# A change to a kernel

A Trainium2 kernel in Tile. Each change is traced through the code before it is run; then its result is given, and at the end why.

## The inputs

From the reference program:

~~~python
kernel_name = 'mk_perceiver_d4_seqx_r4_ac1f24'
~~~

The reference program's inputs, by name, type and shape:

~~~text
x: float32 [16, 64, 256]
ctx_768: float32 [16, 1024, 192]
mask_BxS2_bk0: bool [16, 1024]
L0_xattn_Wq: float32 [256, 256]
L0_xattn_Wk: float32 [256, 192]
L0_xattn_Wv: float32 [256, 192]
L0_xattn_Wo: float32 [256, 256]
L0_attn_ln_w: float32 [256]
L0_attn_ln_b: float32 [256]
L0_attn_in_proj_w: float32 [1288, 256]
L0_attn_conv_w: float32 [768, 4]
L0_attn_conv_b: float32 [768]
L0_attn_dt_bias: float32 [8]
L0_attn_A_log: float32 [8]
L0_attn_D: float32 [8]
L0_attn_norm_w: float32 [512]
L0_attn_out_proj_w: float32 [256, 512]
L0_ffn_gate_w: float32 [8, 256]
L0_ffn_up_w: float32 [8, 256, 256]
L0_ffn_up_b: float32 [8, 256]
L0_ffn_down_w: float32 [8, 256, 256]
L0_ffn_down_b: float32 [8, 256]
L0_ffn_sh_up_w: float32 [256, 256]
L0_ffn_sh_up_b: float32 [256]
L0_ffn_sh_down_w: float32 [256, 256]
L0_ffn_sh_down_b: float32 [256]
L1_xattn_Wq: float32 [256, 512]
L1_xattn_Wk: float32 [192, 512]
L1_xattn_Wv: float32 [192, 512]
L1_xattn_Wo: float32 [512, 256]
L1_xattn_bo: float32 [256]
L1_attn_norm_w: float32 [256]
L1_attn_in_proj_w: float32 [1024, 256]
L1_attn_in_proj_b: float32 [1024]
L1_attn_conv_w: float32 [512, 512, 4]
L1_attn_conv_b: float32 [512]
L1_attn_out_proj_w: float32 [256, 512]
L1_attn_out_proj_b: float32 [256]
L1_attn_A_log: float32 [512, 16]
L1_attn_D_param: float32 [512]
L1_attn_dt: float32 [512]
L1_attn_B_param: float32 [512, 16]
L1_attn_C_param: float32 [512, 16]
L1_ffn_gate_w: float32 [8, 256]
L1_ffn_w1: float32 [8, 256, 1024]
L1_ffn_b1: float32 [8, 1024]
L1_ffn_w2: float32 [8, 1024, 256]
L1_ffn_b2: float32 [8, 256]
L2_xattn_Wq: float32 [256, 512]
L2_xattn_Wk: float32 [192, 512]
L2_xattn_Wv: float32 [192, 512]
L2_xattn_Wo: float32 [512, 256]
L2_xattn_bo: float32 [256]
L2_attn_in_proj_w: float32 [1024, 256]
L2_attn_conv_w: float32 [512, 1, 4]
L2_attn_conv_b: float32 [512]
L2_attn_x_proj_w: float32 [48, 512]
L2_attn_dt_proj_w: float32 [512, 16]
L2_attn_dt_proj_b: float32 [512]
L2_attn_A_log: float32 [512, 16]
L2_attn_D: float32 [512]
L2_attn_norm_w: float32 [512]
L2_attn_out_proj_w: float32 [256, 512]
L2_ffn_gate_w: float32 [8, 256]
L2_ffn_correction_bias: float32 [8]
L2_ffn_Wg: float32 [8, 256, 128]
L2_ffn_Wu: float32 [8, 256, 128]
L2_ffn_Wd: float32 [8, 128, 256]
L2_ffn_Wg_s: float32 [256, 128]
L2_ffn_Wu_s: float32 [256, 128]
L2_ffn_Wd_s: float32 [128, 256]
L3_xattn_ln_x_g: float32 [192]
L3_xattn_ln_x_b: float32 [192]
L3_xattn_ln_l_g: float32 [256]
L3_xattn_ln_l_b: float32 [256]
L3_xattn_qn_g: float32 [64]
L3_xattn_kn_g: float32 [64]
L3_xattn_Wq: float32 [256, 256]
L3_xattn_Wkv: float32 [512, 192]
L3_xattn_Wlkv: float32 [512, 256]
L3_xattn_Wo: float32 [256, 256]
L3_xattn_bo: float32 [256]
L3_attn_Wq: float32 [256, 256]
L3_attn_Wk: float32 [256, 256]
L3_attn_Wv: float32 [256, 256]
L3_attn_Wo: float32 [256, 256]
L3_ffn_wg: float32 [256, 8]
L3_ffn_w1: float32 [8, 256, 1024]
L3_ffn_b1: float32 [8, 1024]
L3_ffn_w2: float32 [8, 1024, 256]
L3_ffn_b2: float32 [8, 256]
~~~

## The kernel

This version passes the check below. Parts that the changes do not touch are left out, as marked.

~~~python
from contextlib import ExitStack
import concourse.bass as bass
import concourse.tile as tile
from concourse import bass_utils, mybir
from concourse._compat import with_exitstack
from concourse.masks import make_identity
F32 = mybir.dt.float32
U8 = mybir.dt.uint8
AF = mybir.ActivationFunctionType
ALU = mybir.AluOpType
AX = mybir.AxisListType
PSUM = bass.MemoryType.PSUM
P = 128
B, TQ, D = 16, 64, 256
N = B * TQ
NT = N // P
S, C = 1024, 192
C1 = C - P
NKC = S // P
# ... lines 20 to 34 left out
    ("L3_xattn_ln_x_g", 2), ("L3_xattn_ln_x_b", 2), ("L3_xattn_ln_l_g", 2), ("L3_xattn_ln_l_b", 2),
    ("L3_xattn_qn_g", 1), ("L3_xattn_kn_g", 1),
    ("L3_ffn_b1", 64),
)
ROWS = Table(
    ("L0_ffn_sh_down_b", D), ("L1_xattn_bo", D), ("L1_attn_out_proj_b", D), ("L2_xattn_bo", D), ("L3_xattn_bo", D)
)
BCS = Table(("L0_attn_dt_bias", 8), ("L0_attn_A_log", 8), ("L0_attn_D", 8), ("L2_ffn_correction_bias", 8))
def bc(ap, axis, n):
    ap = ap.unsqueeze(axis)
    shape = list(ap.shape)
    shape[axis] = n
    return ap.to_broadcast(shape)
# ... lines 48 to 53 stand in the diff
        self.wpool = ctx.enter_context(tc.tile_pool(name="w", bufs=5))
        self.small = ctx.enter_context(tc.tile_pool(name="small", bufs=2))
        self.ident = self.const.tile([P, P], F32, name="ident")
        make_identity(nc, self.ident)
        self.ones = self.const.tile([P, P], F32, name="ones")
        nc.vector.memset(self.ones, 1.0)
        self.mhalf = self.const.tile([P, 64], F32, name="mhalf")
        nc.vector.memset(self.mhalf, -0.5)
        self.pcol = self.const.tile([P, COLS.n], F32, name="pcol")
        nc.scalar.dma_start(out=self.pcol, in_=a["pcol"])
        self.prow = self.const.tile([1, ROWS.n], F32, name="prow")
        nc.scalar.dma_start(out=self.prow, in_=a["prow"])
# ... lines 66 to 70 left out
        self.X = self.resid.tile([P, NT, D], F32, name="X")
        self.xn = self.resid.tile([P, NT, D], F32, name="xn")
        self.xnT = self.resid.tile([P, 2, N], F32, name="xnT")
    def make_masks(self):
        nc, const = self.nc, self.const
        self.leq = const.tile([P, P], F32, name="leq")
        nc.gpsimd.affine_select(
            out=self.leq, in_=self.ones, pattern=[[1, P]], compare_op=ALU.is_ge, fill=0.0, base=0, channel_multiplier=-1
        )
        self.gts = const.tile([P, P], F32, name="gts")
        nc.gpsimd.affine_select(
            out=self.gts, in_=self.ones, pattern=[[-1, P]], compare_op=ALU.is_gt, fill=0.0, base=0, channel_multiplier=1
# ... lines 83 to 87 left out
        nc.gpsimd.affine_select(
            out=self.lt8,
            in_=self.ones[:, 0:64].rearrange("p (e j) -> p e j", j=8),
# ... lines 91 to 97 left out
        lo, hi = COLS.at[name]
        return self.pcol[:p, lo + i : lo + i + n]
    def cols(self, name):
        lo, hi = COLS.at[name]
        return self.pcol[:, lo:hi]
    def row(self, name):
        lo, hi = ROWS.at[name]
        return self.prow[:, lo:hi]
    def bcast(self, name):
        lo, hi = BCS.at[name]
        return self.pbc[:, lo:hi]
    def w(self, src, shape, name):
# ... lines 110 to 117 stand in the diff
        else:
            self.nc.scalar.copy(out, in_)
    def rsqrt(self, out, in_, scale, eps, n):
        nc = self.nc
        t = self.small.tile([P, 64], F32, tag="rs", name="rs")
        p = out.shape[0]
        nc.gpsimd.tensor_scalar(t[:p, :n], in_, scale, eps, ALU.mult, ALU.add)
        nc.gpsimd.tensor_tensor(out, t[:p, :n], self.mhalf[:p, :n], ALU.pow)
    def layernorm(self, dst, src, eps=1e-5):
        nc = self.nc
        st = self.small.tile([P, NT, 6], F32, tag="st", name="st")
        mv = self.small.tile([P, NT, 2], F32, tag="mv", name="mv")
# ... lines 130 to 138 left out
    def to_T(self, dst, src, pool, tag, w=None, b=None):
        for g in range(2):
            for c in range(2):
                ps = pool.tile([P, 512], F32, tag=tag, name="psT")
                for k in range(4):
                    self.nc.tensor.transpose(
                        ps[:, k * P : (k + 1) * P], src[:, 4 * g + k, c * P : (c + 1) * P], self.ident
                    )
                out = dst[:, c, g * 512 : (g + 1) * 512]
                if w is None:
                    self.copy(c, out, ps)
                elif b is None:
# ... lines 151 to 153 left out
    def xattn_pools(self, es, L):
        tc = self.tc
        return (
            es.enter_context(tc.tile_pool(name=f"{L}one", bufs=1)),
            es.enter_context(tc.tile_pool(name=f"{L}two", bufs=2)),
            es.enter_context(tc.tile_pool(name=f"{L}thr", bufs=3)),
            es.enter_context(tc.tile_pool(name=f"{L}ps_s", bufs=2, space=PSUM)),
            es.enter_context(tc.tile_pool(name=f"{L}ps_t", bufs=2, space=PSUM)),
            es.enter_context(tc.tile_pool(name=f"{L}ps_o", bufs=1, space=PSUM)),
        )
    def load_ctxT(self, pool, b):
        cT = pool.tile([P, S + 512], F32, tag="cT", name="cT")
        self.nc.sync.dma_start(out=cT, in_=self.a["ctxT"][b])
        return cT[:, :S], cT[:, S:]
    def scores_exp(self, ps, pr, sm):
        nc = self.nc
        nm = self.small.tile([P, 1], F32, tag="nm", name="nm", bufs=4)
        nc.vector.tensor_reduce(nm, ps, AX.X, ALU.max, negate=True)
        nc.scalar.activation(pr, ps, AF.Exp, bias=nm, accum_out=sm)
    def transpose_keys(self, dst, pr, pool):
        for jh in range(2):
# ... lines 175 to 181 stand in the diff
        H = 16
        wq = self.w(a[f"{L}_Wq"].rearrange("(k p) n -> p k n", p=P), [P, 2, D], "wq")
        wk = self.w(a[f"{L}_Wk"].rearrange("(k p) n -> p k n", p=P), [P, 2, D], "wk")
        wv = self.w(a[f"{L}_Wv"].rearrange("(k p) n -> p k n", p=P), [P, 2, D], "wv")
        wo = self.w(a[f"{L}_Wo"].rearrange("(k p) n -> p k n", p=P), [P, 4, D], "wo")
        with ExitStack() as es:
            one, two, thr, ps_s, ps_t, ps_o = self.xattn_pools(es, L)
            own = one.tile([P, 2], F32, name="own")
            nc.vector.tensor_reduce(
                own, self.ident.rearrange("p (g h d) -> p h g d", h=2, d=16), AX.XY, ALU.add
            )
            nc.vector.tensor_scalar(own, own, 0.25, None, ALU.mult)
            eye2 = one.tile([P, TQ], F32, name="eye2")
            nc.gpsimd.tensor_tensor(eye2, self.ident[:, :TQ], self.ident[:, TQ:], ALU.add)
            spread = one.tile([P, 2, P], F32, name="spread")
            nc.gpsimd.memset(spread, 0.0)
            for e in range(2):
                for h in range(2):
                    c0 = 32 * (2 * e + h)
                    nc.gpsimd.memset(spread[64 * h : 64 * h + 64, e, c0 : c0 + 32], 1.0)
            vs = []
            for i in range(2):
                v = one.tile([P, NKC, H, 32], F32, name=f"v{i}")
                nc.gpsimd.memset(v, 0.0)
                vs.append(v)
            self.layernorm(self.xn, self.X)
            self.to_T(self.xnT, self.xn, ps_t, "t")
            qb = one.tile([P, 2, B, 2, TQ], F32, name="qb")
            for g in range(2):
                for m in range(2):
                    ps = ps_s.tile([P, 1024], F32, tag="s", name="psq")
                    for k in range(2):
                        self.mm(
                            ps[:, :512],
                            wq[:, k, m * P : (m + 1) * P],
                            self.xnT[:, k, g * 512 : (g + 1) * 512],
# ... lines 218 to 221 left out
                    bs = slice(g * 8, g * 8 + 8)
                    nc.vector.tensor_scalar(qb[:, m, bs, 0, :], src, own[:, 0:1], None, ALU.mult)
                    nc.scalar.mul(qb[:, m, bs, 1, :], src, own[:, 1:2])
            oT = None
            for b in range(B):
                c0, c1 = self.load_ctxT(two, b)
                kT = two.tile([P, 2, S], F32, tag="kT", name="kT")
                for m in range(2):
                    ps = ps_s.tile([P, S], F32, tag="s", name="psk")
                    ms = slice(m * P, (m + 1) * P)
                    for n in range(2):
                        cols = slice(n * 512, (n + 1) * 512)
                        self.mm(ps[:, cols], wk[:, 0, ms], c0[:, cols], True, False)
                    for n in range(2):
                        cols, rows = slice(n * 512, (n + 1) * 512), slice(n * 64, (n + 1) * 64)
                        self.mm(ps[:, cols], wk[rows, 1, ms], c1[rows, :], False, True)
                    nc.scalar.copy(kT[:, m, :], ps)
                v = vs[b % 2]
                for jh in range(2):
                    ps = ps_s.tile([P, 2, 2, D], F32, tag="s", name="psv")
                    for n in range(2):
                        for i in range(2):
                            j = 4 * n + 2 * jh + i
                            self.mm(ps[:, n, i], c0[:, j * P : (j + 1) * P], wv[:, 0, :], i == 0, False)
                    for i in range(2):
                        for n in range(2):
                            rows = slice(n * 64, (n + 1) * 64)
                            jj = 2 * jh + i
                            self.mm(
                                ps[:, n, i], c1[rows, jj * P : (jj + 1) * P], wv[rows, 1, :], False, i == 1
# ... lines 252 to 257 left out
                sums = two.tile([P, 2, 4], F32, tag="sums", name="sums")
                o = ps_o.tile([P, 4, TQ], F32, tag="o", name="o")
                for c in range(4):
                    pT = thr.tile([P, NKC, 2, P], F32, tag="pT", name="pT")
                    pss = [ps_s.tile([P, S], F32, tag="s", name="pss") for _ in range(2)]
                    m = c // 2
                    for n in range(2):
                        cols = slice(n * 512, (n + 1) * 512)
                        for e in range(2):
                            r = ((2 * c + e) % 4) * 32
                            ql = qb[r : r + 32, m, b].rearrange("p h q -> p (h q)")
                            self.mm(pss[e][:, cols], ql, kT[r : r + 32, m, cols])
                    for e in range(2):
                        pr = thr.tile([P, S], F32, tag="pr", name="pr")
                        self.scores_exp(pss[e], pr, sums[:, e, c : c + 1])
                        self.transpose_keys(pT[:, :, e, :], pr, ps_t)
                    for j in range(NKC):
                        for h in range(4):
                            self.mm(
                                o[32 * h : 32 * h + 32, c, :],
                                v[:, j, 4 * c + h, :],
                                pT[:, j, h // 2, (h % 2) * TQ : (h % 2 + 1) * TQ],
                                j == 0,
                                j == NKC - 1,
                            )
                ri = two.tile([P, 2, 4], F32, tag="ri", name="ri")
                nc.vector.reciprocal(ri, sums)
                rd = two.tile([P, 2, 4, TQ], F32, tag="rd", name="rd")
                nc.gpsimd.tensor_tensor(
                    rd.rearrange("p e c q -> p (e c) q"),
                    bc(eye2, 1, 8),
                    bc(ri.rearrange("p e c -> p (e c)"), 2, TQ),
                    ALU.mult,
                )
                pb = ps_o.tile([P, 4, TQ], F32, tag="pb", name="pb")
                for e in range(2):
                    self.mm(pb, spread[:, e, :], rd[:, e], e == 0, e == 1)
                rb = two.tile([P, 4, TQ], F32, tag="rb", name="rb")
                nc.scalar.copy(rb, pb)
                if b % 2 == 0:
                    oT = two.tile([P, 4, 2, TQ], F32, tag="oT", name="oT")
                nc.vector.tensor_tensor(oT[:, :, b % 2, :], o, rb, ALU.mult)
                if b % 2 == 1:
                    t = b // 2
                    ps = ps_s.tile([P, 1024], F32, tag="s", name="psy")
                    for c in range(4):
# ... lines 304 to 310 stand in the diff
        wv = self.w(a[f"{L}_Wv"].rearrange("(k p) n -> p k n", p=P), [P, 2, 512], "wv")
        wo = self.w(a[f"{L}_Wo"].rearrange("(k p) n -> p k n", p=P), [P, 4, D], "wo")
# ... lines 313 to 409 stand in the diff
        sm = self.small.tile([P, 1], F32, tag="sm", name="sm", bufs=4)
        ri = self.small.tile([P, 1], F32, tag="ri", name="ri", bufs=4)
        nc.vector.tensor_reduce(nm, ps, AX.X, ALU.max, negate=True)
        nc.scalar.activation(out, ps, AF.Exp, bias=nm, accum_out=sm)
        nc.vector.reciprocal(ri, sm)
        nc.vector.tensor_scalar(out, out, ri, None, ALU.mult)
    def mamba2(self):
        nc, tc, a = self.nc, self.tc, self.a
        L = "L0_attn"
        HD, NH = 64, 8
        w_in = a[f"{L}_in_proj_wT"].rearrange("(k p) n -> p k n", p=P)
        wx = self.w(w_in[:, :, 512:1280], [P, 2, 768], "wx")
        wz = self.w(w_in[:, :, 0:512], [P, 2, 512], "wz")
        wdt = self.w(w_in[:, :, 1280:1288], [P, 2, 8], "wdt")
        wo = self.w(a[f"{L}_out_proj_wT"].rearrange("(k p) n -> p k n", p=P), [P, 4, D], "wo")
        with ExitStack() as es:
            one = es.enter_context(tc.tile_pool(name=f"{L}one", bufs=1))
            two = es.enter_context(tc.tile_pool(name=f"{L}two", bufs=2))
            big = es.enter_context(tc.tile_pool(name=f"{L}big", bufs=2, space=PSUM))
            mid = es.enter_context(tc.tile_pool(name=f"{L}mid", bufs=4, space=PSUM))
            self.layernorm(self.xn, self.X)
            xn2 = one.tile([P, NT, D], F32, name="xn2")
            self.layernorm(xn2, self.xn)
            self.to_T(self.xnT, xn2, mid, "m", f"{L}_ln_w", f"{L}_ln_b")
            nc.gpsimd.tensor_tensor(self.X, self.X, self.xn, ALU.add)
            pdt = mid.tile([P, 512], F32, tag="m", name="pdt")
            for t in range(NT):
                for k in range(2):
                    self.mm(
                        pdt[:, t * NH : (t + 1) * NH], self.xnT[:, k, t * P : (t + 1) * P], wdt[:, k, :], k == 0, k == 1
# ... lines 440 to 442 left out
            nc.vector.tensor_tensor(
                dt,
                pdt[:, : NT * NH].rearrange("p (t h) -> p t h", h=NH),
                bc(self.bcast(f"{L}_dt_bias"), 1, NT),
# ... lines 447 to 451 left out
            nc.vector.tensor_tensor(dtA, dt, bc(eA, 1, NT), ALU.mult)
# ... lines 453 to 455 left out
            for i in range(2):
                xp = one.tile([P, B, TQ + 3], F32, name=f"xpad{i}")
                nc.gpsimd.memset(xp[:, :, 0:3], 0.0)
                xpads.append(xp)
            for c in (4, 5, 0, 1, 2, 3):
                ps = big.tile([P, N], F32, tag="b", name="psx")
                for n in range(2):
                    for k in range(2):
                        self.mm(
                            ps[:, n * 512 : (n + 1) * 512],
                            wx[:, k, c * P : (c + 1) * P],
                            self.xnT[:, k, n * 512 : (n + 1) * 512],
# ... lines 468 to 471 left out
            for t in range(NT):
                tok = slice(t * P, (t + 1) * P)
                px = mid.tile([P, 512], F32, tag="m", name="px")
                for c in range(4):
                    nc.tensor.transpose(px[:, c * P : (c + 1) * P], xc[:, c, tok], self.ident)
                xt = two.tile([P, NH, HD], F32, tag="xt", name="xt")
                nc.scalar.copy(xt, px.rearrange("p (h d) -> p h d", d=HD))
                pg = mid.tile([P, 512], F32, tag="m", name="pg")
                self.mm(pg[:, :P], xc[:, 4, tok], xc[:, 5, tok])
# ... lines 481 to 483 left out
                nc.gpsimd.tensor_tensor(vd, bc(self.gts, 1, NH), bc(dtA[:, t, :], 2, P), ALU.mult)
# ... lines 485 to 487 left out
                m = two.tile([P, NH, P], F32, tag="mm", name="m")
                nc.scalar.activation(m, pe.rearrange("p (h t) -> p h t", t=P), AF.Exp)
                nc.vector.tensor_tensor(m, m, bc(gm, 1, NH), ALU.mult)
                xd = two.tile([P, NH, HD], F32, tag="xd", name="xd")
                nc.gpsimd.tensor_tensor(xd, xt, bc(dt[:, t, :], 2, HD), ALU.mult)
# ... lines 493 to 495 left out
                nc.gpsimd.tensor_tensor(xt, xt, bc(self.bcast(f"{L}_D"), 2, HD), ALU.mult)
# ... lines 497 to 499 left out
                for k in range(2):
                    self.mm(pz, self.xnT[:, k, tok], wz[:, k, :], k == 0, k == 1)
# ... lines 502 to 508 left out
                pt = mid.tile([P, 512], F32, tag="m", name="pt")
                for c in range(4):
                    nc.tensor.transpose(pt[:, c * P : (c + 1) * P], y[:, c * P : (c + 1) * P], self.ident)
                yT = two.tile([P, 4, P], F32, tag="yT", name="yT")
                nc.vector.tensor_tensor(
                    yT, pt.rearrange("p (c t) -> p c t", t=P), bc(self.cols(f"{L}_norm_w"), 2, P), ALU.mult
                )
                po = mid.tile([P, 512], F32, tag="m", name="po")
                for c in range(4):
                    self.mm(po[:, :D], yT[:, c, :], wo[:, c, :], c == 0, c == 3)
                nc.vector.scalar_tensor_tensor(self.X[:, t, :], po[:, :D], rs, self.X[:, t, :], ALU.mult, ALU.add)
# ... lines 520 to 533 left out
    def dwconv(self, out, ps, xpad, pool, w, b, c):
        nc = self.nc
        nc.scalar.copy(xpad[:, :, 3:], ps.rearrange("p (b t) -> p b t", t=TQ))
        acc = pool.tile([P, B, TQ], F32, tag="cacc", name="cacc")
# ... lines 538 to 543 left out
    def mamba_conv(self):
        nc, tc, a = self.nc, self.tc, self.a
        L = "L1_attn"
        w_in = self.w(a[f"{L}_in_proj_wT"].rearrange("(k p) n -> p k n", p=P), [P, 2, 1024], "w_in")
        wc = [self.w(a[f"{L}_conv_wT"][c * P : (c + 1) * P], [P, 4, 512], f"wc{c}") for c in range(4)]
        wo = self.w(a[f"{L}_out_proj_wT"].rearrange("(k p) n -> p k n", p=P), [P, 4, D], "wo")
        with ExitStack() as es:
            one = es.enter_context(tc.tile_pool(name=f"{L}one", bufs=1))
            two = es.enter_context(tc.tile_pool(name=f"{L}two", bufs=2))
            big = es.enter_context(tc.tile_pool(name=f"{L}big", bufs=2, space=PSUM))
            mid = es.enter_context(tc.tile_pool(name=f"{L}mid", bufs=4, space=PSUM))
            def par(n):
                return self.cols(f"{L}_{n}")
# ... lines 557 to 564 left out
            nc.vector.reciprocal(dts, dts)
            nc.vector.tensor_scalar(A2, A2, -1.0, None, ALU.mult)
            nc.vector.tensor_tensor(la, A, bc(dts, 2, 16), ALU.mult)
            nc.scalar.activation(cb2, la2, AF.Exp)
            nc.vector.tensor_scalar(A2, A2, 1e-8, None, ALU.add)
            nc.vector.reciprocal(A2, A2)
# ... lines 571 to 576 left out
            for c in range(4):
                ap = two.tile([P, TQ, 16], F32, tag="ap", name="ap")
                nc.gpsimd.tensor_tensor(ap, bc(la[:, c, :], 1, TQ), bc(lr, 2, 16), ALU.mult)
                nc.scalar.activation(ap, ap, AF.Exp)
                nc.gpsimd.tensor_tensor(ap, ap, bc(cb[:, c, :], 1, TQ), ALU.mult)
                nc.vector.tensor_reduce(K[:, c, :], ap, AX.X, ALU.add)
            nc.vector.tensor_tensor(K[:, :, 0], K[:, :, 0], par("D_param"), ALU.add)
            self.layernorm(self.xn, self.X)
            nc.gpsimd.tensor_tensor(self.X, self.X, self.xn, ALU.add)
# ... lines 586 to 593 left out
            self.to_T(self.xnT, xr, mid, "m", f"{L}_norm_w")
            xp = one.tile([P, 4, B, TQ + 3], F32, name="xp")
            nc.gpsimd.memset(xp[:, :, :, 0:3], 0.0)
            gs = one.tile([P, 4, N], F32, name="gs")
            for c in range(8):
                ps = big.tile([P, N], F32, tag="b", name="psi")
                for n in range(2):
                    for k in range(2):
                        self.mm(
                            ps[:, n * 512 : (n + 1) * 512],
                            w_in[:, k, c * P : (c + 1) * P],
                            self.xnT[:, k, n * 512 : (n + 1) * 512],
# ... lines 606 to 616 left out
            for c in range(4):
# ... lines 618 to 628 left out
                xs = two.tile([P, B, TQ], F32, tag="xs", name="xs")
# ... lines 630 to 632 left out
                acc = two.tile([P, B, TQ], F32, tag="acc", name="acc")
# ... lines 634 to 639 left out
            self.out_proj(o, wo, mid, self.row(f"{L}_out_proj_b"))
    def out_proj(self, oT, wo, pool, bias=None, rs=None):
        nc = self.nc
        K = oT.shape[1]
        for t in range(NT):
            ps = pool.tile([P, 512], F32, tag="m", name="po")
            for c in range(K):
                self.mm(ps[:, :D], oT[:, c, t * P : (t + 1) * P], wo[:, c, :], c == 0, c == K - 1 and bias is None)
            if bias is not None:
                self.mm(ps[:, :D], self.ones[0:1, :], bias, False, True)
            X = self.X[:, t, :]
            if rs is None:
                nc.vector.tensor_tensor(X, X, ps[:, :D], ALU.add)
            else:
                nc.vector.scalar_tensor_tensor(X, ps[:, :D], rs[:, t : t + 1], X, ALU.mult, ALU.add)
    def mamba1(self):
        nc, tc, a = self.nc, self.tc, self.a
        L = "L2_attn"
        NS, Q, TK, G = 16, 4, 256, 4
# ... lines 659 to 661 left out
        wo = self.w(a[f"{L}_out_proj_wT"].rearrange("(k p) n -> p k n", p=P), [P, 4, D], "wo")
        with ExitStack() as es:
            one = es.enter_context(tc.tile_pool(name=f"{L}one", bufs=1))
            wA = one.tile([P, 4, NS], F32, name="wA")
            nc.scalar.activation(wA.rearrange("p c n -> p (c n)"), self.cols(f"{L}_A_log"), AF.Exp)
# ... lines 667 to 669 left out
            nc.gpsimd.tensor_copy(sel, bc(self.ident[:NS, :NS], 2, P))
            for c in range(4):
                nc.vector.tensor_scalar(dD[:, c, :], self.ident, self.col(f"{L}_D", c), None, ALU.mult)
                nc.vector.tensor_scalar(wo[:, c, :], wo[:, c, :], self.col(f"{L}_norm_w", c), None, ALU.mult)
# ... lines 674 to 681 left out
            big = proj.enter_context(tc.tile_pool(name=f"{L}big", bufs=2, space=PSUM))
            mid = proj.enter_context(tc.tile_pool(name=f"{L}mid", bufs=4, space=PSUM))
            self.layernorm(self.xn, self.X)
            self.to_T(self.xnT, self.xn, mid, "m")
            xpads = []
            for i in range(2):
                xp = pone.tile([P, B, TQ + 3], F32, name=f"xpad{i}")
                nc.gpsimd.memset(xp[:, :, 0:3], 0.0)
                xpads.append(xp)
            for c in range(8):
                ps = big.tile([P, N], F32, tag="b", name="psi")
                for n in range(2):
                    for k in range(2):
                        self.mm(
                            ps[:, n * 512 : (n + 1) * 512],
                            w_in[:, k, c * P : (c + 1) * P],
                            self.xnT[:, k, n * 512 : (n + 1) * 512],
# ... lines 699 to 706 left out
            for dst, r in ((xd, 0), (Cr, 2 * NS)):
                px = big.tile([P, N], F32, tag="b", name="px")
                for n in range(2):
                    cols = slice(n * 512, (n + 1) * 512)
                    for c in range(4):
                        self.mm(px[:NS, cols], wx[:, c, r : r + NS], u[:, c, cols], c == 0, c == 3)
# ... lines 713 to 723 left out
            nc.scalar.copy(Bt.rearrange("p t n -> p (t n)"), pB[:, : NT * NS])
            dls = [self.xn, self.xn, self.xnT, self.xnT]
            dls = [
# ... lines 727 to 729 left out
                for i, x in enumerate(dls)
            ]
            for c in range(4):
# ... lines 733 to 744 left out
                for hf in range(2):
                    pt = mid.tile([P, 512], F32, tag="m", name="ptd")
# ... lines 747 to 755 left out
            ps_b = es.enter_context(tc.tile_pool(name=f"{L}ps_b", bufs=3, space=PSUM))
# ... lines 757 to 766 left out
            for q in range(Q):
                tq = slice(q * TK, (q + 1) * TK)
                py = ps_y.tile([P, 2, 2, TK], F32, tag="y", name="py")
                for g in range(NS // G):
                    pc = ps_c.tile([P, 2, G, P], F32, tag="c", name="pc")
                    dBT = []
                    for t in range(2):
                        tt = 2 * q + t
# ... lines 775 to 780 left out
                    for cp in range(2):
# ... lines 782 to 784 left out
                        for ci in range(2):
# ... lines 786 to 795 left out
                            for t in range(2):
                                pb = ps_b.tile([P, G * P], F32, tag="b", name="pb")
# ... lines 798 to 826 left out
                for t in range(2):
                    tt = 2 * q + t
# ... lines 829 to 834 left out
    def rms(self, x, pool, heads, bufs=1):
# ... lines 836 to 838 left out
        p, j, h, _ = x.shape
# ... lines 840 to 844 left out
    def xattn3(self):
        nc, tc, a = self.nc, self.tc, self.a
        L = "L3_xattn"
        H, KT = 4, NKC + 1
        KEYS = KT * P
        wq = self.w(a[f"{L}_WqT"].rearrange("(k p) n -> p k n", p=P), [P, 2, D], "wq")
        wl = self.w(a[f"{L}_WlkvT"].rearrange("(k p) n -> p k n", p=P), [P, 2, 512], "wl")
        wx = self.w(a[f"{L}_WkvT"].rearrange("(k p) n -> p k n", p=P), [P, 2, 512], "wx")
        wo = self.w(a[f"{L}_WoT"].rearrange("(k p) n -> p k n", p=P), [P, 2, D], "wo")
        with ExitStack() as es:
# ... lines 855 to 858 left out
            ps_s = es.enter_context(tc.tile_pool(name=f"{L}ps_s", bufs=1, space=PSUM))
            d_off = dram.tile([B, KEYS], F32, name="d_off")
            mask8 = two.tile([B, S], U8, tag="pr", name="mask8")
            nc.scalar.dma_start(out=mask8, in_=a["mask"])
            off = two.tile([B, S], F32, tag="pr", name="off")
# ... lines 864 to 876 left out
            pb = mid.tile([P, 512], F32, tag="m", name="pbx")
# ... lines 878 to 898 left out
            for t in range(NT):
# ... lines 900 to 905 left out
                pt = mid.tile([P, 512], F32, tag="m", name="ptq")
# ... lines 907 to 928 left out
            oT = self.xn.rearrange("p t d -> p (t d)").rearrange("p (c n) -> p c n", c=2)
            pl = None
            for b in range(B):
                tok = slice(b * TQ, (b + 1) * TQ)
                own = slice(b % 2 * 64, b % 2 * 64 + 64)
                other = slice(64 - b % 2 * 64, 128 - b % 2 * 64)
                cx = one.tile([P, NKC, C], F32, tag="cx", name="cx")
                nc.sync.dma_start(out=cx, in_=a["ctxP"][b])
                c0, c1 = self.load_ctxT(two, b)
# ... lines 938 to 950 left out
                for j in range(NKC // 2):
                    pp = [mid.tile([P, 512], F32, tag="m", name="pkv") for _ in range(2)]
                    for n in range(2):
                        jj = 4 * n + j
# ... lines 955 to 958 left out
                    for n in range(2):
                        jj = 4 * n + j
# ... lines 961 to 981 left out
                for c in range(2):
                    for j0 in range(0, KT, 4):
                        pt = mid.tile([P, 512], F32, tag="m", name="ptk")
# ... lines 985 to 993 left out
                sums = self.small.tile([P, 2], F32, tag="sums", name="sums")
                for c in range(2):
                    ps = ps_s.tile([P, 3 * 512], F32, tag="s", name="pss")
                    ql = qb[:, c, b].rearrange("p h q -> p (h q)")
                    for n0 in range(0, KEYS, 512):
                        cols = slice(n0, min(n0 + 512, KEYS))
                        self.mm(ps[:, cols], ql, kT[:, c, cols])
                    pr = two.tile([P, KEYS], F32, tag="pr", name="pr")
# ... lines 1002 to 1006 left out
                    pT = two.tile([P, KT, P], F32, tag="pT", name="pT")
                    for j0 in range(0, KT, 4):
                        pt = mid.tile([P, 512], F32, tag="m", name="ptp")
# ... lines 1010 to 1026 left out
                ri = self.small.tile([P, 2], F32, tag="ri2", name="ri2")
                nc.vector.reciprocal(ri, sums)
                rd = two.tile([P, 2, TQ], F32, tag="rd", name="rd")
                nc.gpsimd.tensor_tensor(rd, bc(eye2, 1, 2), bc(ri, 2, TQ), ALU.mult)
                pb = mid.tile([P, 512], F32, tag="m", name="pb")
                self.mm(pb[:, :P], same, rd)
                rb = two.tile([P, 2, TQ], F32, tag="rb", name="rb")
# ... lines 1034 to 1036 left out
    def attn3(self):
        nc, tc, a = self.nc, self.tc, self.a
        L = "L3_attn"
        H, HD = 16, 16
# ... lines 1041 to 1043 left out
        wv = self.w(a[f"{L}_Wv"].rearrange("(k p) n -> p k n", p=P), [P, 2, D], "wv")
        wo = self.w(a[f"{L}_Wo"].rearrange("(k p) n -> p k n", p=P), [P, 4, D], "wo")
        with ExitStack() as es:
# ... lines 1047 to 1049 left out
            ps_s = es.enter_context(tc.tile_pool(name=f"{L}ps_s", bufs=1, space=PSUM))
            ps_o = es.enter_context(tc.tile_pool(name=f"{L}ps_o", bufs=1, space=PSUM))
# ... lines 1052 to 1065 left out
            for t in range(NT):
                tok = slice(t * P, (t + 1) * P)
# ... lines 1068 to 1082 left out
                for i in range(2):
                    pt = mid.tile([P, 4, P], F32, tag="m", name="pt")
# ... lines 1085 to 1100 left out
                for g in range(8):
                    c, h = divmod(2 * g, 4)
                    for b in range(2):
                        ql = qb[:, c, b, h : h + 2, :].rearrange("p h q -> p (h q)")
                        self.mm(ps[:, g, b, :], ql, ka[:, c, b * TQ : (b + 1) * TQ])
                pr = two.tile([P, 8, 2, TQ], F32, tag="pr", name="pr")
# ... lines 1107 to 1113 left out
                pT = two.tile([P, 8, 2, TQ], F32, tag="pT", name="pT")
# ... lines 1115 to 1123 left out
                oT = two.tile([P, 4, P], F32, tag="oT", name="oT")
# ... lines 1125 to 1136 left out
        ps = pool.tile([P, 512], F32, tag=tag, name="pgate")
# ... lines 1138 to 1150 left out
        m = self.small.tile([P, NT], F32, tag="g2", name="g2")
# ... lines 1152 to 1205 left out
    def moe_pools(self, es, L):
        tc = self.tc
        return (
            es.enter_context(tc.tile_pool(name=f"{L}one", bufs=1)),
            es.enter_context(tc.tile_pool(name=f"{L}two", bufs=2)),
            es.enter_context(tc.tile_pool(name=f"{L}big", bufs=2, space=PSUM)),
            es.enter_context(tc.tile_pool(name=f"{L}mid", bufs=4, space=PSUM)),
# ... lines 1213 to 1215 left out
        L = "L0_ffn"
# ... lines 1217 to 1261 left out
        L = "L1_ffn"
# ... lines 1263 to 1278 left out
        L = "L2_ffn"
# ... lines 1280 to 1327 left out
        L = "L3_ffn"
# ... lines 1329 to 1340 left out
            before = one.tile([P, 2 * NT, 8], F32, name="before")
# ... lines 1342 to 1384 left out
    L = "L0_xattn"
# ... lines 1386 to 1389 left out
    for L in ("L1_xattn", "L2_xattn"):
# ... lines 1391 to 1394 left out
    L = "L0_attn"
    d[f"{L}_in_proj_wT"] = i[f"{L}_in_proj_w"].T
    d[f"{L}_out_proj_wT"] = i[f"{L}_out_proj_w"].T
    L = "L1_attn"
# ... lines 1399 to 1401 left out
    L = "L2_attn"
# ... lines 1403 to 1478 left out
~~~

## The check

Each version is built for the chip and then run in the instruction-level simulator with its race detector on. The run must end, and the outputs must be finite and agree with the reference within bounds. A version can fail by a data race, a semaphore race, a deadlock, NaN or inf, wrong values, a read of memory that it has not written, or a refusal by the build. The simulator fills memory that was never written with NaN and refuses most reads of bytes that still belong to an earlier tile. Tile gives a tile its slot at its first write; tiles of one tag take their slots in the order in which the code first writes them, while other ready work may be reordered; a deadlock over slots is found when the kernel is built. The race detector takes semaphore waits and drains, with what follows from them, as order. Queue order serves between TensorE's matmuls and transposes, except in the row-tile case below; on another engine it does not order a compute instruction's write after an earlier compute instruction's read, whatever the distance. It also counts as data races, when nothing orders them, two engines on one PSUM bank and 32-partition quadrant, reads included; two matmuls from different row tiles of one tiling mode into one bank and quadrant; and two Pool instructions in which different Q7 cores both read or both write the same 16 partitions, the cores being counted from each operand's start partition. A wait on an engine's compute instruction covers its earlier compute instructions. Most reads of SBUF or PSUM bytes last written under another tensor's name are refused, padding included.

## Change 1, to the kernel above

~~~diff
--- before.py
+++ after.py
@@ -48,6 +48,7 @@
 class Net:
     def __init__(self, ctx, tc, a):
         self.ctx, self.tc, self.nc, self.a = ctx, tc, tc.nc, a
+        self.set_order(False)
         nc = self.nc
         self.const = ctx.enter_context(tc.tile_pool(name="const", bufs=1))
         self.resid = ctx.enter_context(tc.tile_pool(name="resid", bufs=1))
@@ -110,8 +111,18 @@
         t = self.wpool.tile(shape, F32, tag="w", name=name)
         self.nc.gpsimd.dma_start(out=t, in_=src)
         return t
+    def in_order(self, ins):
+        if self.ordered:
+            if self.last_pe is not None:
+                order = mybir.DependencyInfo(mybir.DependencyClass.NoSync, mybir.DependencyReason.DATA)
+                self.tc.add_manual_dep(ins.ins, self.last_pe, order, reason="in_order")
+            self.last_pe = ins.ins.name
+    def set_order(self, on):
+        self.ordered, self.last_pe = on, None
     def mm(self, out, lhsT, rhs, start=True, stop=True):
-        self.nc.tensor.matmul(out, lhsT=lhsT, rhs=rhs, start=start, stop=stop)
+        self.in_order(self.nc.tensor.matmul(out, lhsT=lhsT, rhs=rhs, start=start, stop=stop))
+    def tr(self, out, in_):
+        self.in_order(self.nc.tensor.transpose(out, in_, self.ident))
     def copy(self, i, out, in_):
         if i % 2 == 0:
             self.nc.vector.tensor_copy(out, in_)
@@ -175,7 +186,7 @@
             pt = pool.tile([P, 512], F32, tag="t", name="pst")
             for j in range(4):
                 jj = jh * 4 + j
-                self.nc.tensor.transpose(pt[:, j * P : (j + 1) * P], pr[:, jj * P : (jj + 1) * P], self.ident)
+                self.tr(pt[:, j * P : (j + 1) * P], pr[:, jj * P : (jj + 1) * P])
             self.copy(jh, dst[:, jh * 4 : jh * 4 + 4, :], pt.rearrange("p (j q) -> p j q", q=P))
     def xattn_direct(self, L):
         nc, a = self.nc, self.a
@@ -304,7 +315,7 @@
                         self.mm(ps[:, :D], oT[:, c].rearrange("p b q -> p (b q)"), wo[:, c, :], c == 0, c == 3)
                     nc.vector.tensor_tensor(self.X[:, t, :], self.X[:, t, :], ps[:, :D], ALU.add)
     def xattn_folded(self, L):
-        nc, a = self.nc, self.a
+        nc, tc, a = self.nc, self.tc, self.a
         H, DK = 8, 64
         wq = self.w(a[f"{L}_Wq"].rearrange("(k p) n -> p k n", p=P), [P, 2, 512], "wq")
         wkT = self.w(a[f"{L}_WkT"].rearrange("(k p) n -> p k n", p=P), [P, 4, 2 * P], "wkT")
@@ -313,97 +324,139 @@
         G, G2 = 8, 4
         T, T2 = G * TQ, G2 * TQ
         with ExitStack() as es:
-            one, two, thr, ps_s, ps_t, ps_o = self.xattn_pools(es, L)
+            one = es.enter_context(tc.tile_pool(name=f"{L}one", bufs=1))
+            two = es.enter_context(tc.tile_pool(name=f"{L}two", bufs=2))
+            thr = es.enter_context(tc.tile_pool(name=f"{L}thr", bufs=3))
+            ps_s = es.enter_context(tc.tile_pool(name=f"{L}ps_s", bufs=2, space=PSUM))
+            ps_t = es.enter_context(tc.tile_pool(name=f"{L}ps_t", bufs=2, space=PSUM))
+            ps_o = es.enter_context(tc.tile_pool(name=f"{L}ps_o", bufs=1, space=PSUM))
             self.layernorm(self.xn, self.X)
             self.to_T(self.xnT, self.xn, ps_t, "t")
-            for g in range(B // G):
+            self.set_order(True)
+            qws, ctxs, cxs, sums, pTs, outs, ocs = {}, {}, {}, {}, {}, {}, {}
+            def queries(g, m):
+                if m == 0:
+                    qws[g] = two.tile([P, 2, G, H, TQ], F32, tag="qw", name="qw", bufs=1)
                 tok = slice(g * T, (g + 1) * T)
-                qw = one.tile([P, 2, G, H, TQ], F32, tag="qw", name="qw")
-                for m in range(4):
-                    qT = two.tile([P, T], F32, tag="qT", name="qT")
-                    ps = ps_t.tile([P, T], F32, tag="t", name="psq")
-                    for k in range(2):
-                        self.mm(ps, wq[:, k, m * P : (m + 1) * P], self.xnT[:, k, tok], k == 0, k == 1)
-                    nc.scalar.mul(qT, ps, float(DK**-0.5))
-                    pss = [ps_s.tile([P, 1024], F32, tag="s", name="psqw") for _ in range(2)]
+                qT = two.tile([P, T], F32, tag="qT", name="qT")
+                ps = ps_t.tile([P, T], F32, tag="t", name="psq")
+                for k in range(2):
+                    self.mm(ps, wq[:, k, m * P : (m + 1) * P], self.xnT[:, k, tok], k == 0, k == 1)
+                nc.scalar.mul(qT, ps, float(DK**-0.5))
+                pss = [ps_s.tile([P, 1024], F32, tag="s", name="psqw") for _ in range(2)]
+                for i in range(2):
+                    for hh in range(2):
+                        r = slice(hh * DK, (hh + 1) * DK)
+                        self.mm(pss[hh][:, i * 512 : (i + 1) * 512], wkT[r, m, i * P : (i + 1) * P], qT[r, :])
+                for hh in range(2):
                     for i in range(2):
-                        for hh in range(2):
-                            r = slice(hh * DK, (hh + 1) * DK)
-                            self.mm(pss[hh][:, i * 512 : (i + 1) * 512], wkT[r, m, i * P : (i + 1) * P], qT[r, :])
-                    for hh in range(2):
+                        self.copy(
+                            i,
+                            qws[g][:, i, :, 2 * m + hh, :],
+                            pss[hh][:, i * 512 : (i + 1) * 512].rearrange("p (b q) -> p b q", q=TQ),
+                        )
+            def load(b):
+                ctxs[b] = self.load_ctxT(two, b)
+                cxs[b] = two.tile([P, NKC, C], F32, tag="cx", name="cx")
+                nc.sync.dma_start(out=cxs[b], in_=a["ctxP"][b])
+                pTs[b] = two.tile([P, NKC, 512], F32, tag="pT", name="pT")
+                sums[b] = two.tile([P, 4], F32, tag="sums", name="sums")
+            def scores(b, r):
+                if r == 0:
+                    load(b)
+                c0, c1 = ctxs[b]
+                qw = qws[b // G]
+                ps = ps_s.tile([P, S], F32, tag="s", name="pss")
+                ql = [qw[:, i, b % G, 2 * r : 2 * r + 2, :].rearrange("p h q -> p (h q)") for i in range(2)]
+                for n in range(2):
+                    cols = slice(n * 512, (n + 1) * 512)
+                    self.mm(ps[:, cols], ql[0], c0[:, cols], True, False)
+                for n in range(2):
+                    cols, rows = slice(n * 512, (n + 1) * 512), slice(n * 64, (n + 1) * 64)
+                    self.mm(ps[:, cols], ql[1][rows], c1[rows, :], False, True)
+                pr = thr.tile([P, S], F32, tag="pr", name="pr")
+                self.scores_exp(ps, pr, sums[b][:, r : r + 1])
+                return pr
+            def values(b, r):
+                if r == 0:
+                    outs[b] = [ps_o.tile([P, 512], F32, tag=n, name=n) for n in ("o0", "o1")]
+                o0, o1 = outs[b]
+                for j in (2 * r, 2 * r + 1):
+                    self.mm(o0, cxs[b][:, j, 0:P], pTs[b][:, j, :], j == 0, j == NKC - 1)
+                for j in (2 * r, 2 * r + 1):
+                    rows = slice((j % 2) * 64, (j % 2 + 1) * 64)
+                    self.mm(o1[rows, :], cxs[b][:, j, P:C], pTs[b][:, j, :], j < 2, j >= NKC - 2)
+            def diag(b):
+                ri = two.tile([P, 4], F32, tag="ri", name="ri")
+                nc.vector.reciprocal(ri, sums[b])
+                rd = one.tile([P, 4, P], F32, tag="rd", name="rd")
+                nc.gpsimd.tensor_tensor(rd, bc(self.ident, 1, 4), bc(ri, 2, P), ALU.mult)
+                return rd
+            def divide(b, rd):
+                pb = ps_t.tile([P, 512], F32, tag="t", name="pb")
+                self.mm(pb, self.ones, rd)
+                rb = one.tile([P, 512], F32, tag="rb", name="rb")
+                nc.scalar.copy(rb, pb)
+                if b % G2 == 0:
+                    ocs[b // G2] = one.tile([P, 2, H, T2], F32, tag="oc", name="oc")
+                ts = slice(b % G2 * TQ, (b % G2 + 1) * TQ)
+                for i, o in enumerate(outs[b]):
+                    nc.vector.tensor_tensor(
+                        ocs[b // G2][:, i, :, ts],
+                        o.rearrange("p (h q) -> p h q", q=TQ),
+                        rb.rearrange("p (h q) -> p h q", q=TQ),
+                        ALU.mult,
+                    )
+            def output(g2):
+                oc = ocs[g2]
+                oT = one.tile([P, 4, T2], F32, tag="oT", name="oT")
+                for mp in range(2):
+                    ps = ps_t.tile([P, 2, T2], F32, tag="t", name="pso")
+                    for mi in range(2):
                         for i in range(2):
-                            self.copy(
-                                i,
-                                qw[:, i, :, 2 * m + hh, :],
-                                pss[hh][:, i * 512 : (i + 1) * 512].rearrange("p (b q) -> p b q", q=TQ),
-                            )
-                for bi in range(G):
-                    b = g * G + bi
-                    c0, c1 = self.load_ctxT(two, b)
-                    cx = two.tile([P, NKC, C], F32, tag="cx", name="cx")
-                    nc.sync.dma_start(out=cx, in_=a["ctxP"][b])
-                    bo2 = bi % G2
-                    if bo2 == 0:
-                        oc = one.tile([P, 2, H, T2], F32, tag="oc", name="oc")
-                    pT = two.tile([P, NKC, 512], F32, tag="pT", name="pT")
-                    sums = two.tile([P, 4], F32, tag="sums", name="sums")
-                    for r in range(4):
-                        ps = ps_s.tile([P, S], F32, tag="s", name="pss")
-                        ql = [qw[:, i, bi, 2 * r : 2 * r + 2, :].rearrange("p h q -> p (h q)") for i in range(2)]
-                        for n in range(2):
-                            cols = slice(n * 512, (n + 1) * 512)
-                            self.mm(ps[:, cols], ql[0], c0[:, cols], True, False)
-                        for n in range(2):
-                            cols, rows = slice(n * 512, (n + 1) * 512), slice(n * 64, (n + 1) * 64)
-                            self.mm(ps[:, cols], ql[1][rows], c1[rows, :], False, True)
-                        pr = thr.tile([P, S], F32, tag="pr", name="pr")
-                        self.scores_exp(ps, pr, sums[:, r : r + 1])
-                        self.transpose_keys(pT[:, :, r * P : (r + 1) * P], pr, ps_t)
-                    o0 = ps_o.tile([P, 512], F32, tag="o0", name="o0")
-                    o1 = ps_o.tile([P, 512], F32, tag="o1", name="o1")
-                    for j in range(NKC):
-                        self.mm(o0, cx[:, j, 0:P], pT[:, j, :], j == 0, j == NKC - 1)
-                    for j in range(NKC):
-                        rows = slice((j % 2) * 64, (j % 2 + 1) * 64)
-                        self.mm(o1[rows, :], cx[:, j, P:C], pT[:, j, :], j < 2, j >= NKC - 2)
-                    ri = two.tile([P, 4], F32, tag="ri", name="ri")
-                    nc.vector.reciprocal(ri, sums)
-                    rd = one.tile([P, 4, P], F32, tag="rd", name="rd")
-                    nc.gpsimd.tensor_tensor(rd, bc(self.ident, 1, 4), bc(ri, 2, P), ALU.mult)
-                    pb = ps_t.tile([P, 512], F32, tag="t", name="pb")
-                    self.mm(pb, self.ones, rd)
-                    rb = one.tile([P, 512], F32, tag="rb", name="rb")
-                    nc.scalar.copy(rb, pb)
-                    ts = slice(bo2 * TQ, (bo2 + 1) * TQ)
-                    for i, o in enumerate((o0, o1)):
-                        nc.vector.tensor_tensor(
-                            oc[:, i, :, ts],
-                            o.rearrange("p (h q) -> p h q", q=TQ),
-                            rb.rearrange("p (h q) -> p h q", q=TQ),
-                            ALU.mult,
-                        )
-                    if bo2 == G2 - 1:
-                        oT = one.tile([P, 4, T2], F32, tag="oT", name="oT")
-                        for m in range(4):
-                            ps = ps_s.tile([P, 1024], F32, tag="s", name="pso")
-                            for i in range(2):
-                                for hh in range(2):
-                                    h = 2 * m + hh
-                                    self.mm(
-                                        ps[hh * DK : (hh + 1) * DK, :T2],
-                                        wv[:, i, h * DK : (h + 1) * DK],
-                                        oc[:, i, h, :],
-                                        i == 0,
-                                        i == 1,
-                                    )
-                            self.copy(m, oT[:, m, :], ps[:, :T2])
-                        for tt in range(T2 // P):
-                            t = ((b + 1 - G2) * TQ) // P + tt
-                            ps = ps_s.tile([P, 1024], F32, tag="s", name="psy")
-                            for m in range(4):
-                                self.mm(ps[:, :D], oT[:, m, tt * P : (tt + 1) * P], wo[:, m, :], m == 0, False)
-                            self.mm(ps[:, :D], self.ones[0:1, :], self.row(f"{L}_bo"), False, True)
-                            nc.vector.tensor_tensor(self.X[:, t, :], self.X[:, t, :], ps[:, :D], ALU.add)
+                            for hh in range(2):
+                                h = 4 * mp + 2 * mi + hh
+                                self.mm(
+                                    ps[hh * DK : (hh + 1) * DK, mi, :],
+                                    wv[:, i, h * DK : (h + 1) * DK],
+                                    oc[:, i, h, :],
+                                    i == 0,
+                                    i == 1,
+                                )
+                    self.copy(mp, oT[:, 2 * mp : 2 * mp + 2, :], ps)
+                for tt in range(T2 // P):
+                    t = g2 * T2 // P + tt
+                    ps = ps_t.tile([P, 512], F32, tag="t", name="psy")
+                    self.mm(ps[:, :D], self.ones[0:1, :], self.row(f"{L}_bo"), True, False)
+                    for m in range(4):
+                        self.mm(ps[:, :D], oT[:, m, tt * P : (tt + 1) * P], wo[:, m, :], False, m == 3)
+                    nc.vector.tensor_tensor(self.X[:, t, :], self.X[:, t, :], ps[:, :D], ALU.add)
+            for m in range(4):
+                queries(0, m)
+            steps = [(b, r) for b in range(B) for r in range(4)]
+            pr = scores(0, 0)
+            for i, (b, r) in enumerate(steps):
+                ahead = steps[i + 1] if i + 1 < len(steps) else None
+                if ahead and ahead[0] % G == 0 and ahead[1] == 0:
+                    for m in range(4):
+                        queries(ahead[0] // G, m)
+                nxt = scores(*ahead) if ahead else None
+                if r == 0 and b > 0:
+                    rd = diag(b - 1)
+                self.transpose_keys(pTs[b][:, :, r * P : (r + 1) * P], pr, ps_t)
+                if b > 0:
+                    values(b - 1, r)
+                    if r == 3:
+                        divide(b - 1, rd)
+                if r == 0 and b % G2 == 1 and b > 1:
+                    output(b // G2 - 1)
+                pr = nxt
+            rd = diag(B - 1)
+            for r in range(4):
+                values(B - 1, r)
+            divide(B - 1, rd)
+            output(B // G2 - 1)
+            self.set_order(False)
     def softmax(self, out, ps):
         nc = self.nc
         nm = self.small.tile([P, 1], F32, tag="nm", name="nm", bufs=4)
~~~

### Trace

1. The hunks in order.
 - `__init__`: adds `self.set_order(False)`.
 - Helpers: adds `in_order`, `set_order` and `tr`; `mm` is now routed through `in_order`.
 - `transpose_keys`: uses `self.tr`.
 - `xattn_folded` head: also binds `tc`.
 - Pools: the same six pools are opened inline. `qw` moves from `one` to `two` with `bufs=1`.
 - Body: becomes closures in a software pipeline over 64 steps (b, r). Tags are `qw`, `qT`, `cT`, `cx`, `pT`, `sums`, `pr`, `ri`, `rd`, `rb`, `oc`, `oT`; PSUM tags are `s`, `t`, `o0`, `o1`.
 - `output`: its PSUM tiles move from tag `s` to tag `t`, two m share one bank, and the bias matmul comes first.

2. Is the ordering helper well formed? `self.ordered, self.last_pe = on, None` runs before any `mm`, so both names exist. With `ordered` False, `in_order` does nothing, so the other layers keep their behaviour. With it True, the later instruction is `ins.ins` and the target is the stored name of the earlier one. The argument order is from-instruction, then target name, and the edge points at the instruction to be followed. No edge points forward, and `set_order(True)` restarts from None for the second layer. The edge is NoSync, so only PE queue order comes from it. The Trainium skill (TensorE) says that matmuls start and complete in program order, and these edges replace no data wait on another engine.

3. PSUM space. `ps_s`: 2 slots of [P,1024] F32, 4 banks. `ps_t`: 2 slots of at most 512 F32, 2 banks; the new `[P, 2, T2]` is 2*256*4 = 2048 bytes, one bank. `ps_o`: `o0` and `o1`, 2 banks. The total is 8, which fits. In SBUF `qw` is 2*8*8*64*4 = 32768 bytes in one slot, as before; its `bufs=1` keeps it from doubling. The other shapes and counts are the same, so there is no growth.

4. Pipeline start. `queries(0, 0..3)` writes all of `qws[0]`: i in 0..1, head 2m+hh in 0..7, eight batches. `scores(0,0)` calls `load(0)`, which fills `cT` and `cx`. At step (0,0): scores(0,1), transposes of pr(0,0) into `pTs[0]` columns 0..127, no values. By step (0,3) all four 128-column blocks of `pTs[0]` are traced. That step also traces scores(1,0). `values(0,0)` comes at step (1,0), so every byte of `pTs[0]` that it reads has been written.

5. The `cx` slots. `load(b)` is traced in step (b-1,3), before `values(b-2,3)` in that same step. With two slots, `cx[2]` is written by a line that stands ahead of the last reads of `cx[0]` in step (1,3). Is this a slot deadlock? The DMA must wait for `values(0,3)`. That needs `pTs[0]`, `cx[0]` and the PE predecessors: scores(2,0), which reads `ctxs[2]` and `qw`, and the transposes of pr(1,3). None reads `cx[2]`, whose first reader is `values(2,0)` in step (3,0). The sync queue holds cT[2], then cx[2]. cT[2] needs only scores(0,3) finished, so it is not behind the blocked transfer. The next sync DMA, cT[3], is needed at step (2,3), after `values(0,3)`. A release depends on all accessors of a tile, those traced later included, so there is no early overwrite; and since `values(0,3)` waits for nothing that needs `cx[2]`, there is no cycle.

6. `pT` and `sums`. `pTs[b]` is named in step (b-1,3), but its first write is the copy in step (b,0). Its predecessor in that slot, `pTs[b-2]`, is last read in step (b-1,3), which is earlier. `sums[b]` is first written by the Exp of scores(b,0) in step (b-1,3); `sums[b-2]` was read by `diag(b-2)` in step (b-1,0). Both close.

7. `qw` with one slot. Step (7,3) has ahead = (8,0) and traces `queries(1, m)`. Scores(7,3) was traced in step (7,2), so every reader of `qws[0]` stands earlier on PE. The copies can take the slot. Each query round needs both `s` slots; the score tile of (7,3) leaves through the reduce and Exp, which need a `pr` slot and one of the four `nm` slots. `pr` has three, and pr(7,0) was transposed in step (7,0). No wait points forward.

8. `o0`, `o1`, `rd`, `rb`. `outs[b-1]` starts at step (b,0) and is read in `divide` at step (b,3); `outs[b]` starts in step (b+1,0). The PE write waits for the DVE multiplies, which wait on `rb`, which waits on `pb`; `pb` precedes it in PE order. `rd` is made at (b,0), read at (b,3) and made again at (b+1,0). The variable `rd` still names the right tile at r == 3. `rb` alternates copy and multiplies.

9. Accumulation left open across four steps. `o0` starts at j = 0 and ends at 7. `o1` rows 0..63 start at j = 0 and rows 64..127 at j = 1; these are separate quadrant pairs. By the Trainium skill (PSUM), a start clears bits only for its own bank and the written quadrants. Transposes and scores in between write other banks, so partial sums survive. All these matmuls have K = 128, so no row tiles differ.

10. Two m in one bank in `output`. For hh = 0 (quadrants 0 and 1) the order is mi=0 i=0 start, mi=0 i=1 add, mi=1 i=0 start, mi=1 i=1 add. The second start clears the bits of columns 0..255 but leaves their data, and that group is finished. hh = 1 uses quadrants 2 and 3. The manual edges keep this order. Head index 4*mp+2*mi+hh equals 2m+hh for m = 2*mp+mi, matching `oT[:, 2 * mp : 2 * mp + 2, :]`. The single copy reads the bank after all eight matmuls.

11. Bias first. `self.mm(ps[:, :D], self.ones[0:1, :], ..., True, False)` writes all 128 partitions and 256 columns and sets the bits, and the four `wo` matmuls add. The K = 1 and K = 128 mix in one bank stood in the removed lines in the other order. K = 128 uses all rows and is not another row tile of the small mode. The sum differs only in rounding.

12. Row tiles. In `scores`, rows 0..63 go to bank n=0 and rows 64..127 to bank n=1. In `queries`, hh selects both the row half and the `s` tile, so no bank gets both. Slot reuse passes through DVE or ACT reads, whose semaphore waits separate old and new writers.

13. `oc` and the outputs. `ocs[0]` gets b = 0..3 in steps (1,3)..(4,3). `output(0)` runs at step (5,0), since 5//4-1 = 0. `ocs[1]` is first written in step (5,3), afterwards, so one slot serves. Later outputs come at b = 9 and 13, and the tail gives `output(3)`. Rows t = 2*g2+tt cover 0..7 once each.

14. The end. Step (15,3) has no ahead: it transposes pr(15,3), runs `values(14,3)` and `divide(14)`. The tail runs `diag(15)`, values 0..3, `divide(15)` and `output(3)`. X is added to only in `output`, and late `queries(1)` reads `xnT`, which nothing in this layer rewrites.

15. Weighing. No step led to a failure. The riskiest access is the `cx` load traced before the last reads of its slot's former tile. It closes because `values(b-2,3)` needs nothing from the new `cx`. A remaining doubt is the builder's treatment of the manual edges. The forecast is a pass.

Verdict before the run: it passes the check (chance of passing: 86 in 100).

### Result

The version passed the check. It also gave the right result on a Trainium2 chip.

## Why change 1 passed

A near version read memory that it had not written, or went out of bounds:

~~~text
RuntimeError: Attempt to read data for sbuf tensor oc_7288 (id: 660) accessed memory that's potentially conflicting with
  - xn2_5660 (line 484, id: 466)
  - combT_6480 (line 1225, id: 589)
~~~

From that version to this one:

~~~diff
--- before.py
+++ after.py
@@ -449,5 +449,5 @@
                     if r == 3:
                         divide(b - 1, rd)
-                if r == 0 and b % G2 == 0 and b > 0:
+                if r == 0 and b % G2 == 1 and b > 1:
                     output(b // G2 - 1)
                 pr = nxt
~~~

The easiest place to break is the distance between `divide(b - 1, rd)`, which fills `oc`, and `output(b // G2 - 1)`, which reads all of it. `divide` for batch 3 runs only at step (4,3), under `if r == 3`, and writes columns 192..255 of `ocs[0]`. The line `if r == 0 and b % G2 == 1 and b > 1:` calls `output(0)` at step (5,0), after that write. It is also before step (5,3), where `divide(4)` starts `ocs[1]`, so the single slot serves both.

The near version has `if r == 0 and b % G2 == 0 and b > 0:`. It calls `output(0)` at step (4,0), when only batches 0..2 have been divided. `oc[:, i, h, :]` then reads 64 columns per head that nobody has written. Its message names `oc_7288` over bytes of `xn2_5660` and `combT_6480`, tiles of other names. The message does not name the column range or the step; columns 192..255 of the first `oc` are the likely ones. The deciding rules are that Tile takes dependencies from traced accesses, so a read traced before its write cannot wait for it, and the check's rule against bytes last written under another name. The order comes from the code, the refusal from the message.

The trace in hindsight. The forecast was right. Step 13 decided it: it sets `divide` for b = 0..3 at steps (1,3)..(4,3), `output(0)` at (5,0) and `ocs[1]` at (5,3), and all three recount correctly. Step 15 names the `cx` load as the riskiest access; the near run shows that the place of `output`, closed in step 13, was a tight one too. Step 2 rested on an assumed reading of the manual dependency call, and step 15 left that doubt open; the result settles that it builds and causes no deadlock in this kernel. Step 11's mix of K = 1 and K = 128 in one bank cited no rule for that mix; the checker accepted it and the chip gave the right result.

To carry over. When a loop is skewed so that a producer runs some steps late, write down the step of the last partial write of each collected tile and check that its reader is traced after it, and before the next tile in a single slot is first written.
